# A change to a kernel

A Trainium2 kernel in raw Bass. Each change is traced through the code before it is run; then its result is given, and at the end why.

## The inputs

From the reference program:

~~~python
kernel_name = 'mk_macaron_d4_jaxref_r8_278f67'
~~~

The reference program's inputs, by name, type and shape:

~~~text
L0_attn_x: float32 [1, 2048, 128]
L0_attn_Wq: float32 [128, 1024]
L0_attn_Wk: float32 [128, 256]
L0_attn_Wv: float32 [128, 256]
L0_attn_Wconv: float32 [1536, 4]
L0_attn_Wa: float32 [128, 16]
L0_attn_Walpha: float32 [128, 16]
L0_attn_Wb: float32 [128, 4]
L0_attn_A_log: float32 [16]
L0_attn_dt_bias: float32 [16]
L0_attn_norm_w: float32 [64]
L0_attn_Wo: float32 [1024, 128]
L0_ffn_router_w: float32 [8, 128]
L0_ffn_router_b: float32 [8]
L0_ffn_expert_w: float32 [8, 128, 128]
L0_ffn_expert_b: float32 [8, 128]
L1_attn_W_in: float32 [128, 384]
L1_attn_b_in: float32 [384]
L1_attn_W_out: float32 [128, 128]
L1_attn_b_out: float32 [128]
L1_ffn_rw1: float32 [128, 128]
L1_ffn_rb1: float32 [128]
L1_ffn_rw2: float32 [128, 8]
L1_ffn_rb2: float32 [8]
L1_ffn_we1: float32 [8, 128, 512]
L1_ffn_be1: float32 [8, 512]
L1_ffn_we2: float32 [8, 512, 128]
L1_ffn_be2: float32 [8, 128]
L2_attn_guidance_trajectories: float32 [64, 128]
L2_ffn_router_gate: float32 [8, 128]
L2_ffn_w_gate: float32 [8, 512, 128]
L2_ffn_router_up: float32 [8, 128]
L2_ffn_w_up: float32 [8, 512, 128]
L2_ffn_router_down: float32 [8, 512]
L2_ffn_w_down: float32 [8, 128, 512]
L3_attn_a: float32 [128]
L3_attn_b: float32 [128]
L3_attn_w_out: float32 [128, 128]
L3_attn_b_out: float32 [128]
L3_ffn_router_w: float32 [128, 16]
L3_ffn_wg_r: float32 [16, 128, 32]
L3_ffn_wu_r: float32 [16, 128, 32]
L3_ffn_wd_r: float32 [16, 32, 128]
L3_ffn_wg_s: float32 [2, 128, 64]
L3_ffn_wu_s: float32 [2, 128, 64]
L3_ffn_wd_s: float32 [2, 64, 128]
~~~

## The kernel

This version passes the check below. Parts that the changes do not touch are left out, as marked.

~~~python
import numpy as np
import concourse.bass as bass
from concourse import mybir
from contextlib import ExitStack
F32 = mybir.dt.float32
BF16 = mybir.dt.bfloat16
ACT = mybir.ActivationFunctionType
ALU = mybir.AluOpType
AX = mybir.AxisListType
P = 128
D = 128
T = 2048
TB = 512
NB = T // TB
TPB = TB // P
# ... lines 16 to 20 left out
        self.sem, self.start = sem, LEAD
    def at(self, n):
        return n + (self.start + 1)
class Later:
    def __init__(self, counter, by):
        self.counter, self.by, self.sem = counter, by, counter.sem
    def at(self, n):
        return self.counter.at(n + self.by)
# ... lines 29 to 34 left out
        self.bank = [psum[:, b * TB:(b + 1) * TB] for b in range(8)]
# ... lines 36 to 60 left out
class Norm:
    def __init__(self, k, st, xn, left=0, apart=False, variance_bank=1, early=False, later=0, centre_bank=0, ln="ln"):
        self.k, self.xn, self.left, self.early = k, xn, left, early
        self.bank0, self.bank1, self.ln = k.bank[centre_bank], k.bank[variance_bank], ln
        self.square, self.sd = st("ln_square", [P, TB]), st("ln_sd", [P, P])
# ... lines 66 to 68 left out
        self.variance = Later(k.counter(ln + "_variance"), later)
        self.deviation = Later(k.counter(ln + "_deviation"), later)
        self.inverted = Later(k.counter(ln + "_inverted"), later)
        self.spread = Later(k.counter(ln + "_spread"), later)
# ... lines 73 to 80 left out
    def pe_centre(self, pe, n):
        if self.early:
            pe.wait_ge(self.copied.sem, self.copied.at(n - 1))
        else:
            pe.wait_ge(self.normed.sem, self.normed.at(n - 1))
        pe.matmul(self.bank0[:, :], self.k.centre[:, :], self.k.x[:, bass.ts(n, TB)],
                  start=True, stop=True).then_inc(self.centred.sem, 1)
    def act_square(self, act, n):
        act.wait_ge(self.centred.sem, self.centred.at(n))
        act.activation(self.square[:, :], self.bank0[:, :], ACT.Square).then_inc(self.squared.sem, 1)
        copy = act.activation(self.here(n) if self.apart is None else self.apart[:, :], self.bank0[:, :], ACT.Copy)
        if self.early:
            copy.then_inc(self.copied.sem, 1)
    def pe_variance(self, pe, n):
        if self.early:
            pe.wait_ge(self.normed.sem, self.normed.at(n - 1))
        pe.wait_ge(self.squared.sem, self.squared.at(n))
        for j in range(TPB):
            mm = pe.matmul(self.bank1[32 * j:32 * j + 32, 0:P], self.k.mean[:, 0:32], self.square[:, j * P:(j + 1) * P],
                           start=True, stop=True)
        mm.then_inc(self.variance.sem, 1)
    def act_deviation(self, act, n):
        act.wait_ge(self.variance.sem, self.variance.at(n))
        act.activation(self.sd[:, :], self.bank1[:, 0:P], ACT.Sqrt,
                       bias=self.k.ln_eps[:, :]).then_inc(self.deviation.sem, 1)
    def dve_invert(self, dve, n):
        dve.wait_ge(self.deviation.sem, self.deviation.at(n))
        dve.reciprocal(self.sd[:, :], self.sd[:, :]).then_inc(self.inverted.sem, 1)
    def pe_spread(self, pe, n):
        pe.wait_ge(self.inverted.sem, self.inverted.at(n))
        for j in range(TPB):
            mm = pe.matmul(self.bank1[:, j * P:(j + 1) * P], self.k.ident[:, 32 * j:32 * j + 1].to_broadcast([P, P]),
                           self.sd[:, :], start=True, stop=True)
        mm.then_inc(self.spread.sem, 1)
    def dve_norm(self, dve, n, scale=None):
        dve.wait_ge(self.spread.sem, self.spread.at(n))
        here = self.here(n) if self.apart is None else self.xn[:, :]
        centred = here if self.apart is None else self.apart[:, :]
        if scale is None:
            last = dve.tensor_tensor(here, self.bank1[:, :], centred, ALU.mult)
        else:
            last = dve.scalar_tensor_tensor(here, self.bank1[:, :], scale, centred, ALU.mult, ALU.mult)
        last.then_inc(self.normed.sem, 1)
class Route:
    def __init__(self, k, st, name, experts, routers, topk, denominator, rows, bias=None, later=0, bank=1):
        self.k, self.E, self.R, self.topk, self.denominator, self.bias = k, experts, routers, topk, denominator, bias
        self.rows, self.bank1 = rows, k.bank[bank]
        W = self.W = experts * routers
        G = self.G = TPB * routers
# ... lines 130 to 164 left out
    def dve_choose(self, dve, n):
        k, E, G, W, g = self.k, self.E, self.G, self.W, self.by_group
# ... lines 167 to 196 left out
    def dve_weigh(self, dve, n):
        E, G, W, g = self.E, self.G, self.W, self.by_group
# ... lines 199 to 238 left out
class Ahead:
    def __init__(self, k, st, stage, w, loaded, xn=None, banks=(1,), later=NB, scratch=None, norm_later=NB, centre_bank=0, bank=1):
        self.k, self.stage, self.w, self.loaded, self.route = k, stage, w, loaded, None
        self.xn = k.xn if xn is None else xn
        self.norm = Norm(k, st, self.xn, variance_bank=banks[0], later=norm_later, early=(stage == "A1"),
                         centre_bank=centre_bank)
        self.second = Norm(k, st, self.xn, variance_bank=banks[1], later=norm_later, centre_bank=centre_bank) if len(banks) > 1 else None
        self.scale = w["b"] if stage == "A3" else None
# ... lines 247 to 254 left out
    def pe(self, pe, step, n=0):
        if step == "centre":
            self.norm.pe_centre(pe, n)
        elif step == "variance":
            self.norm.pe_variance(pe, n)
        elif step == "spread":
            self.norm.pe_spread(pe, n)
        elif self.route is None:
            return
        elif step == "hidden" and self.stage == "L1":
            pe.wait_ge(self.k.loaded, self.loaded)
            pe.wait_ge(self.norm.normed.sem, self.norm.normed.at(0))
            pe.matmul(self.k.bank[1][:, :], self.w["rw1"], self.xn[:, 0:TB], start=True, stop=True).then_inc(self.r_pre.sem, 1)
        elif step == "logits" and self.stage == "L1":
            pe.wait_ge(self.r_hid.sem, self.r_hid.at(0))
            pe.matmul(self.k.bank[1][0:8, :], self.w["rw2"], self.hidden[:, :], start=True, stop=True).then_inc(self.route.logits.sem, 1)
        elif step == "logits":
            pe.wait_ge(self.k.loaded, self.loaded)
            pe.wait_ge(self.norm.normed.sem, self.norm.normed.at(0))
            pe.matmul(self.route.bank1[0:self.route.W, :], self.w["router_gate_up" if self.stage == "L2" else "router"],
                      self.xn[:, 0:TB], start=True, stop=True).then_inc(self.route.logits.sem, 1)
        elif step == "by_token":
            self.route.pe_by_token(pe, 0)
        elif step == "turn":
            self.route.pe_turn_back(pe, 0)
    def act(self, act, step, n=0):
        if step == "square":
            self.norm.act_square(act, n)
        elif step == "deviation":
            self.norm.act_deviation(act, n)
        elif self.route is None:
            return
        elif step == "hidden" and self.stage == "L1":
            act.wait_ge(self.r_pre.sem, self.r_pre.at(0))
            act.activation(self.hidden[:, :], self.k.bank[1][:, :], ACT.Silu, bias=self.w["rb1"]).then_inc(self.r_hid.sem, 1)
        elif step == "logits":
            self.route.act_logits_out(act, 0)
        elif step == "exp":
            self.route.act_exp(act, 0)
        elif step == "rows":
            self.route.act_rows(act, 0)
    def dve(self, dve, step, n=0):
        if step == "invert":
            self.norm.dve_invert(dve, n)
        elif step == "norm":
            self.norm.dve_norm(dve, n, scale=self.scale)
        elif self.route is None:
            return
        elif step == "choose":
            self.route.dve_choose(dve, 0)
        elif step == "weigh":
            self.route.dve_weigh(dve, 0)
def two_ahead(eng, main, steps, route_step, norm_step, begun=False, norm_after=None, route_after=None):
    if not begun:
        for step in range(steps):
            norm_step(0, step)
        for step in range(steps):
# ... lines 312 to 314 left out
        for step in range(steps):
# ... lines 316 to 337 left out
def top1_ffn(k, w, loads=(), follows=None):
    nc, E = k.nc, 8
    with ExitStack() as s:
        st = lambda name, shape, dt=F32: s.enter_context(nc.sbuf_tensor(k.fresh(name), shape, dt))
        xn = k.xn
        rows = k.rows
        scaled = st("scaled", [P, 2, TB])
        norm = Norm(k, st, xn, variance_bank=5)
        route = Route(k, st, "route", E, 1, 1, "all", rows, bias=w["router_b"])
        spread, scale, used = (k.counter(x) for x in ("spread", "scaled", "expert_used"))
        y_ready, x_done = k.counter("y_ready"), k.counter("x_done")
# ... lines 349 to 351 left out
        ahead = follows(k, st, later=NB, banks=(5,)) if follows else None
        @block.tensor
        def _(pe):
            def logits(n):
# ... lines 356 to 394 left out
            def norm_after(step):
                ahead.pe(pe, {0: 'centre', 2: 'variance', 5: 'spread'}.get(step))
            def route_after(step):
                ahead.pe(pe, {0: 'hidden', 1: 'logits', 2: 'by_token', 7: 'turn'}.get(step))
            two_ahead(pe, expert, E, route_step, norm_step,
                      norm_after=norm_after if ahead else None, route_after=route_after if ahead else None)
        @block.scalar
        def _(act):
# ... lines 403 to 414 left out
            def norm_after(step):
                ahead.act(act, {0: 'square', 2: 'deviation'}.get(step))
            def route_after(step):
                ahead.act(act, {0: 'hidden', 1: 'logits', 4: 'exp', 7: 'rows'}.get(step))
            two_ahead(act, lambda n, e: None, E, route_step, norm_step,
                      norm_after=norm_after if ahead else None, route_after=route_after if ahead else None)
        @block.vector
        def _(dve):
# ... lines 423 to 439 left out
            def add_to_x(n):
                dve.wait_ge(y_ready.sem, y_ready.at(n))
                xb = k.x[:, bass.ts(n, TB)]
                dve.scalar_tensor_tensor(xb, bank_y[:, :], 0.5, xb, ALU.mult, ALU.add).then_inc(x_done.sem, 1)
            def norm_after(step):
                ahead.dve(dve, {4: 'invert', 6: 'norm'}.get(step))
            def route_after(step):
                ahead.dve(dve, {3: 'choose', 5: 'weigh'}.get(step))
            two_ahead(dve, expert, E, route_step, norm_step,
                      norm_after=norm_after if ahead else None, route_after=route_after if ahead else None)
# ... lines 450 to 452 left out
def top2_silu_ffn(k, w, loads=(), begun=False, follows=None):
    nc, E, C = k.nc, 8, 4
    with ExitStack() as s:
        st = lambda name, shape, dt=F32: s.enter_context(nc.sbuf_tensor(k.fresh(name), shape, dt))
        xn = k.xn
        rows = k.rows
# ... lines 459 to 462 left out
        norm = Norm(k, st, xn)
        route = Route(k, st, "route", E, 1, 2, "chosen", rows, bias=w["rb2"])
        spread, spread_out = k.counter("spread"), k.counter("spread_out")
        r_pre, r_hid = k.counter("router_pre"), k.counter("router_hidden")
        pre, act_done = k.counter("hidden_pre"), k.counter("hidden_done")
        y_ready, x_done = k.counter("y_ready"), k.counter("x_done")
        block = s.enter_context(nc.Block())
        load_meanwhile(k, block, loads)
        ahead = follows(k, st, later=NB) if follows else None
# ... lines 472 to 578 left out
        def _(dve):
# ... lines 580 to 587 left out
            def expert(n, e):
                xb = k.x[:, bass.ts(n, TB)]
# ... lines 590 to 597 left out
                dve.scalar_tensor_tensor(xb, weighted[:, :], 0.5, xb, ALU.mult,
                                         ALU.add).then_inc(x_done.sem, 1)
# ... lines 600 to 618 left out
def top2_linear_ffn(k, w, loads=(), begun=False, follows=None):
    nc, E, C = k.nc, 8, 4
    with ExitStack() as s:
        st = lambda name, shape, dt=F32: s.enter_context(nc.sbuf_tensor(k.fresh(name), shape, dt))
        xn = k.xn
        rows = k.rows
# ... lines 625 to 630 left out
        norm = Norm(k, st, xn)
        route = Route(k, st, "route", E, 2, 2, "chosen", rows)
        down_route = Route(k, st, "down_route", E, 1, 2, "chosen", down_rows)
        spread, scale = k.counter("spread"), k.counter("scaled")
# ... lines 635 to 637 left out
        y_ready, x_done = k.counter("y_ready"), k.counter("x_done")
        block = s.enter_context(nc.Block())
        load_meanwhile(k, block, loads)
        ahead = follows(k, st, later=0, banks=(1, 2)) if follows else None
# ... lines 642 to 644 left out
        def _(pe):
            def prepare(n, step):
# ... lines 647 to 655 left out
                elif step == 3:
                    pe.wait_ge(norm.normed.sem, norm.normed.at(n))
                    pe.matmul(k.bank[1][0:2 * E, :], w["router_gate_up"], xn[:, bass.ts(n, TB)],
                              start=True, stop=True).then_inc(route.logits.sem, 1)
# ... lines 660 to 663 left out
            def put_weights(n, i):
                pe.wait_ge(scale.sem, scale.at(n * (2 * E) + i - 2))
                if i == 0:
                    pe.wait_ge(route.rows_ready.sem, route.rows_ready.at(n))
                pe.matmul(k.bank[2 + i % 2][:, :], k.selector[2 * E][:, i, :], rows[:, bass.ts(n, TB)],
                          start=True, stop=True).then_inc(spread.sem, 1)
            def gate(n, h):
# ... lines 671 to 673 left out
                for e in range(h % 2 * 4, h % 2 * 4 + 4):
                    if c == 0:
                        pe.wait_ge(scale.sem, scale.at(n * (2 * E) + e))
# ... lines 677 to 682 left out
            def up(n, h):
                c = h // 2
                if h % 2 == 0:
                    pe.wait_ge(inter_ready.sem, inter_ready.at(n * C + c - 2))
                    if c < 2 and n > 1:
                        pe.wait_ge(x_done.sem, x_done.at((n - 2) * E + (E - 1)))
                for e in range(h % 2 * 4, h % 2 * 4 + 4):
                    if c == 0:
                        pe.wait_ge(scale.sem, scale.at(n * (2 * E) + (E + e)))
# ... lines 692 to 695 left out
            def down(n, e, during):
                pe.wait_ge(down_spread_out.sem, down_spread_out.at(n * E + e - 1))
                if e == 0:
                    pe.wait_ge(norm.normed.sem, norm.normed.at(min(during + 1, NB - 1)))
                    if ahead and during == NB - 1:
                        pe.wait_ge(ahead.second.normed.sem, ahead.second.normed.at(1))
# ... lines 702 to 705 left out
                pe.wait_ge(x_done.sem, x_done.at(n * E + e - 2))
# ... lines 707 to 710 left out
            def down_prepare(n, step):
                if step == 0:
# ... lines 713 to 720 left out
                    mm.then_inc(down_route.logits.sem, 1)
# ... lines 722 to 729 left out
            for n in range(NB):
# ... lines 731 to 745 left out
                for h in range(2 * C):
                    up(n, h)
                    if n == NB - 1 and ahead:
                        if h == 1:
                            pe.wait_ge(scale.sem, scale.at(NB * 2 * E - 1))
# ... lines 751 to 767 left out
        def _(act):
# ... lines 769 to 772 left out
            def down(n, e):
                act.wait_ge(down_spread.sem, down_spread.at(n * E + e))
                act.wait_ge(x_done.sem, x_done.at(n * E + e - 2))
                act.activation(weight[:, e % 2, :], k.bank[0][:, :], ACT.Copy).then_inc(down_spread_out.sem, 1)
# ... lines 777 to 828 left out
        def _(dve):
            def scale_input(n, i):
# ... lines 831 to 834 left out
                dve.wait_ge(spread.sem, spread.at(n * (2 * E) + i))
                dve.tensor_tensor(scaled[:, i, :], xn[:, bass.ts(n, TB)], k.bank[2 + i % 2][:, :],
                                  ALU.mult).then_inc(scale.sem, 1)
# ... lines 838 to 844 left out
            def down(n, e):
                xb = k.x[:, bass.ts(n, TB)]
# ... lines 847 to 851 left out
                dve.scalar_tensor_tensor(xb, weighted[:, :], 0.5, xb, ALU.mult, ALU.add).then_inc(x_done.sem, 1)
# ... lines 853 to 903 left out
def shared_routed_ffn(k, w, loads=(), begun=False, follows=None):
    nc, E, C = k.nc, 16, 4
    with ExitStack() as s:
        st = lambda name, shape, dt=F32: s.enter_context(nc.sbuf_tensor(k.fresh(name), shape, dt))
        xn = k.xn
        rows = k.rows
# ... lines 910 to 912 left out
        norm = Norm(k, st, xn, variance_bank=7)
        route = Route(k, st, "wide_route", E, 1, 2, "chosen+1e-9", rows)
        spread = k.counter("spread")
        gate_ready, up_ready, gate_silu, inter_ready = (
            k.counter(x) for x in ("gate_ready", "up_ready", "gate_silu", "inter_ready"))
        used, y_ready, x_done = k.counter("expert_used"), k.counter("y_ready"), k.counter("x_done")
# ... lines 919 to 922 left out
        ahead = follows(k, st, later=0, banks=(7,)) if follows else None
        @block.tensor
        def _(pe):
# ... lines 926 to 932 left out
            def route_step(n, step):
                if step == 0:
                    pe.wait_ge(norm.normed.sem, norm.normed.at(n))
                    pe.matmul(k.bank[1][0:E, :], w["router"], xn[:, bass.ts(n, TB)],
                              start=True, stop=True).then_inc(route.logits.sem, 1)
# ... lines 938 to 941 left out
            def gate_up(n, c):
# ... lines 943 to 949 left out
                if c < C:
                    pe.matmul(k.bank[2][:, :], k.chunk_selector[:, c, :], rows[:, bass.ts(n, TB)],
                              start=True, stop=True).then_inc(spread.sem, 1)
                pe.matmul(k.bank[6][:, :], w["up"][:, c, :], xn[:, bass.ts(n, TB)],
                          start=True, stop=True).then_inc(up_ready.sem, 1)
            def down(n, c):
                pe.wait_ge(inter_ready.sem, inter_ready.at(n * C1 + c))
                if c == 0:
                    pe.wait_ge(x_done.sem, x_done.at(n - 1))
# ... lines 959 to 961 left out
            def chunk(n, c):
                if c == C1:
                    return
                gate_up(n, c)
                if c > 0:
                    down(n, c - 1)
# ... lines 968 to 976 stand in the diff
                if step == 0:
                    norm.act_square(act, n)
                elif step == 1:
                    norm.act_deviation(act, n)
# ... lines 981 to 987 left out
            def chunk(n, c):
                if c == C1:
                    return
                i = n * C1 + c
                act.wait_ge(gate_ready.sem, gate_ready.at(i))
# ... lines 993 to 1001 stand in the diff
                if step == 2:
                    norm.dve_invert(dve, n)
                elif step == 4:
                    norm.dve_norm(dve, n)
# ... lines 1006 to 1010 left out
            def chunk(n, c):
                if c == C1:
                    return add_to_x(n)
# ... lines 1014 to 1017 left out
                if c < C:
                    dve.tensor_tensor(product[:, :], gated[:, c % 2, :], k.bank[6][:, :], ALU.mult)
                    dve.drain()
                    dve.wait_ge(spread.sem, spread.at(n * C + c))
# ... lines 1022 to 1024 left out
                    dve.tensor_tensor(hidden[:, c % 2, :], gated[:, c % 2, :], k.bank[6][:, :],
                                      ALU.mult).then_inc(inter_ready.sem, 1)
            def add_to_x(n):
                dve.wait_ge(used.sem, used.at(n * C1 + C))
# ... lines 1029 to 1103 stand in the diff
        st = Carve(k.big_upper)
        xn = st("xn", [P, NT, V])
        parts = st("parts", [P, NT, V + 1])
        mixed = st("mixed", [P, NT, V])
        columns = lambda name: st(name, [P, NT])
        var, rstd, mag_sq, mag, floor, inv, along, weight, blend, total = (columns(x) for x in (
            "variance", "rstd", "mag_square", "mag", "mag_floor", "mag_inverse", "dot_scale", "own_scale", "guide_scale", "total"))
# ... lines 1111 to 1113 left out
        guide_turned = junk_st("guide_turned", [P, G])
        guide_mean = junk_st("guide_mean", [G, 1])
        guide_size = junk_st("guide_size", [G, 1])
        guide_unit = junk_st("guide_unit", [G, P])
        guided = junk_st("guided", [G, NB, TB])
        names = ("win_guide_size", "win_guide_unit", "win_guide_turned", "win_guide_ready", "win_centred", "win_projected",
                 "win_deviation", "win_xn", "win_diffed", "win_mag", "win_parts", "win_dot_scale", "win_weight", "win_exp",
                 "win_values", "win_summed", "win_scaled", "win_mixed", "win_guided", "win_guided_out", "win_out", "win_done")
        (guide_sized, guide_united, guide_turn, guide_ready, centred, projected, deviation, xn_ready, diffed, mag_ready,
# ... lines 1123 to 1129 stand in the diff
            return b * TPB + t
        def of(t, b):
            return t[:, b * TPB:(b + 1) * TPB]
        @block.tensor
        def _(pe):
            def centre(b):
                pe.wait_ge(xn_ready.sem, xn_ready.at(b - 2))
                for t in range(TPB):
                    mm = pe.matmul(two_banks(b)[:, t, 0:P], k.x[:, tile(b, t) * P:(tile(b, t) + 1) * P], k.centre[:, :],
                                   start=True, stop=True)
                mm.then_inc(centred.sem, 1)
            def project(b):
                if b == 0:
                    pe.wait_ge(guide_ready.sem, guide_ready.at(0))
                pe.wait_ge(deviation.sem, deviation.at(b))
                for t in range(TPB):
                    mm = pe.matmul(two_banks(b)[:, t, P:V], k.x[:, tile(b, t) * P:(tile(b, t) + 1) * P], guide_turned[:, :],
                                   start=True, stop=True)
                mm.then_inc(projected.sem, 1)
            def differ(b):
                pe.wait_ge(xn_ready.sem, xn_ready.at(b))
                pe.wait_ge(parts_ready.sem, parts_ready.at(b - 2))
                for t in range(TPB):
                    i = tile(b, t)
                    mm = pe.matmul(two_banks(b, 2)[:, t, 0:V], w["step"], xn[:, i, :], start=True, stop=(i == 0))
                    if i > 0:
                        mm = pe.matmul(two_banks(b, 2)[:, t, 0:V], w["step_over"], xn[:, i - 1, :], start=False, stop=True)
                mm.then_inc(diffed.sem, 1)
            def window_sums(b):
                pe.wait_ge(values_ready.sem, values_ready.at(b))
                if b > 1:
                    pe.wait_ge(mixed_ready.sem, mixed_ready.at(b - 2))
                for t in range(TPB):
                    i = tile(b, t)
                    mm = pe.matmul(two_banks(b)[:, t, 0:V + 1], w["band_first"] if i == 0 else w["band"], parts[:, i, :],
                                   start=True, stop=(i == 0))
                    if i > 0:
                        mm = pe.matmul(two_banks(b)[:, t, 0:V + 1], w["band_over"], parts[:, i - 1, :], start=False, stop=True)
# ... lines 1168 to 1184 stand in the diff
            centre(1)
            pe.wait_ge(guide_united.sem, guide_united.at(0))
            pe.matmul(k.bank[4][:, 0:G], guide_unit[:, :], k.ident[0:G, 0:G], start=True, stop=True).then_inc(guide_turn.sem, 1)
            project(0)
            project(1)
            for b in range(NB):
                if b + 2 < NB:
                    centre(b + 2)
                differ(b)
                if b + 2 < NB:
# ... lines 1195 to 1218 stand in the diff
            act.drain()
            act.activation(guide_size[:, :], guide_size[:, :], ACT.Sqrt).then_inc(guide_sized.sem, 1)
            def deviate(b):
# ... lines 1222 to 1226 left out
                act.activation(of(rstd, b), of(var, b), ACT.Sqrt, scale=1.0 / D, bias=k.ln_eps[:, :]).then_inc(deviation.sem, 1)
# ... lines 1228 to 1234 left out
            def exponentials(b):
                for t in range(TPB):
                    i = tile(b, t)
                    last = act.activation(parts[:, i, P:V], parts[:, i, P:V], ACT.Exp, scale=along[:, i:i + 1],
                                          accum_out=total[:, i:i + 1])
                last.then_inc(exped.sem, 1)
            def mix(b):
                act.wait_ge(sum_ready.sem, sum_ready.at(b))
                for t in range(TPB):
                    i = tile(b, t)
                    last = act.activation(mixed[:, i, :], two_banks(b)[:, t, 0:V], ACT.Copy, scale=wsum[:, i:i + 1])
# ... lines 1246 to 1252 stand in the diff
                if b + 2 < NB:
                    deviate(b + 2)
                magnitude(b)
            act.drain()
            act.activation(parts[:, :, V:V + 1].rearrange("p t o -> p (t o)"), mag[:, :], ACT.Tanh, scale=2.0).then_inc(weight_ready.sem, 1)
            act.wait_ge(scale_ready.sem, scale_ready.at(0))
# ... lines 1259 to 1275 stand in the diff
            dve.drain()
            dve.tensor_scalar(guide_mean[:, :], guide_mean[:, :], -1.0 / D, None, ALU.mult)
            dve.wait_ge(guide_sized.sem, guide_sized.at(0))
# ... lines 1279 to 1284 left out
            dve.tensor_scalar(guide_unit[:, :], w["guide_rows"], guide_mean[:, :], guide_size[:, :],
                              ALU.add, ALU.mult).then_inc(guide_united.sem, 1)
            def normalise(b):
                dve.wait_ge(deviation.sem, deviation.at(b))
# ... lines 1289 to 1295 left out
            def keep_parts(b):
                dve.wait_ge(diffed.sem, diffed.at(b))
                dve.tensor_copy(parts[:, b * TPB:(b + 1) * TPB, 0:V], two_banks(b, 2)[:, :, 0:V]).then_inc(parts_ready.sem, 1)
            def values(b):
# ... lines 1300 to 1305 left out
                dve.scalar_tensor_tensor(of(blend, b), of(total, b), 0.4, parts[:, b * TPB:(b + 1) * TPB, V], ALU.mult, ALU.mult)
                dve.drain()
                for t in range(TPB):
                    i = tile(b, t)
                    last = dve.tensor_scalar(parts[:, i, P:V], parts[:, i, P:V], blend[:, i:i + 1], None, ALU.mult)
                last.then_inc(values_ready.sem, 1)
            def invert_sums(b):
                dve.wait_ge(summed.sem, summed.at(b))
                dve.tensor_scalar(of(wsum, b), two_banks(b)[:, :, V], 1e-8, None, ALU.max)
                dve.drain()
                dve.reciprocal(of(wsum, b), of(wsum, b)).then_inc(sum_ready.sem, 1)
# ... lines 1317 to 1323 stand in the diff
            normalise(1)
            for b in range(NB):
                keep_parts(b)
# ... lines 1327 to 1343 left out
            dve.scalar_tensor_tensor(weight[:, :], inv[:, :], 0.6, parts[:, :, V], ALU.mult, ALU.mult)
            dve.drain()
            for b in range(NB):
# ... lines 1347 to 1362 stand in the diff
    nc = k.nc
    HEADS, HD, GH = 16, 8, 4
    GROUPS, KT, QB = HEADS // GH, T // P, NB
# ... lines 1366 to 1374 left out
    with ExitStack() as s:
        st = lambda name, shape, dt=F32: s.enter_context(nc.sbuf_tensor(k.fresh(name), shape, dt))
# ... lines 1377 to 1387 left out
        norm = Norm(k, early, xn, early=True)
# ... lines 1389 to 1420 left out
        ahead = follows(k, Carve(k.first[:, 0:T // 2]), later=0, scratch=Carve(k.first[:, T:])) if follows else None
# ... lines 1422 to 1427 left out
        with nc.Block() as block:
            @block.sync
            def _(sp):
# ... lines 1431 to 1486 left out
                def spread_inverse(i):
# ... lines 1488 to 1492 left out
                    for h in range(GH):
                        sp.dma_start(by_sum[32 * h:32 * h + HD, :],
                                     inverse_rows[h:h + 1, :].to_broadcast([HD, TB])).then_inc(inverse_back.sem, 16)
# ... lines 1496 to 1584 left out
            def _(pe):
# ... lines 1586 to 1655 left out
                def project(i, before):
                    pe.wait_ge(normalised.sem, normalised.at(i))
                    pe.wait_ge(row_max.sem, row_max.at(before))
                    pe.matmul(k.bank[7][:, :], w["out"][:, i // QB * D:(i // QB + 1) * D], sums[:, i % 2, :],
                              start=True, stop=True).then_inc(y_ready.sem, 1)
# ... lines 1661 to 1679 left out
                for i in range(STEPS):
                    for m in range(TILES_OF):
# ... lines 1682 to 1688 left out
                        if h == 2:
                            if kt == PROJECT_AT + 1 and more:
                                if i > 0:
                                    pe.wait_ge(x_done.sem, x_done.at(i - 1))
# ... lines 1693 to 1771 left out
            def _(dve):
# ... lines 1773 to 1787 left out
                def invert(i):
                    dve.wait_ge(sums_dealt.sem, dma(sums_dealt, i + 1))
                    dve.reciprocal(inverse[:, :], inverse[:, :]).then_inc(inverted.sem, 1)
                def add_to_x(i):
                    dve.wait_ge(y_ready.sem, y_ready.at(i))
                    xb = k.x[:, i % QB * TB:(i % QB + 1) * TB]
                    if i // QB < GROUPS - 1:
                        last = dve.tensor_tensor(xb, k.bank[7][:, :], xb, ALU.add)
                    else:
                        last = dve.scalar_tensor_tensor(xb, k.bank[7][:, :], w["out_bias"], xb, ALU.add, ALU.add)
                    last.then_inc(x_done.sem, 1)
# ... lines 1799 to 1834 left out
CH = 128
NCH = T // CH
# ... lines 1837 to 1842 left out
GATES = 40
def project_and_convolve(k, w, scratch, by_head):
    nc = k.nc
    TILES, KTILE = 12, 8
    st = Carve(k.big_high)
    xn = st("xn", [P, 3 + TB])
    norm = Norm(k, st, xn[:, 3:], apart=True)
# ... lines 1850 to 1865 left out
    banks = [k.bank[b] for b in (2, 3)]
# ... lines 1867 to 1881 left out
    with nc.Block() as block:
# ... lines 1883 to 1931 left out
        def _(act):
            def copy(n, j):
# ... lines 1934 to 1940 left out
                act.activation(acc[:, s, :], banks[s][:, :], ACT.Copy,
                               scale=w["conv"][:, 4 * j + 3:4 * j + 4]).then_inc(copied.sem, 1)
# ... lines 1943 to 2082 left out
def run_chunks(k, w, scratch, by_head):
    nc = k.nc
    G, R, HD, PAIRS = 4, 4, 64, 2
    since_rows, step_rows = by_head
    st = Carve(k.big_high)
# ... lines 2088 to 2092 left out
    decay = [k.probs[:, b * 2048:(b + 1) * 2048].rearrange("p (g r t) -> p g r t", g=G, r=R) for b in range(2)]
# ... lines 2094 to 2110 left out
     o_turned, oT_ready, y_ready, x_done) = (k.counter(n) for n in names)
# ... lines 2112 to 2123 left out
    with nc.Block() as block:
# ... lines 2125 to 2157 left out
        def _(pe):
# ... lines 2159 to 2231 left out
            def project(c):
                pe.wait_ge(oT_ready.sem, oT_ready.at(c * 2 + 1))
                for i in range(8):
                    mm = pe.matmul(k.bank[7][:, 0:CH], w["out"][:, i, :], oT[:, i, :], start=(i == 0), stop=(i == 7))
                mm.then_inc(y_ready.sem, 1)
# ... lines 2237 to 2268 left out
        def _(act):
# ... lines 2270 to 2283 left out
            def deviation(c):
                act.wait_ge(var_ready.sem, var_ready.at(c))
                act.activation(o_var[:, :, :, :], o_var[:, :, :, :], ACT.Sqrt).then_inc(sd_ready.sem, 1)
            def oT_copies(c):
                act.wait_ge(y_ready.sem, y_ready.at(c - 1))
                for p in range(PAIRS):
                    act.wait_ge(o_turned.sem, o_turned.at(c * 2 + p))
                    act.activation(flat(oT[:, 4 * p:4 * p + 4, :]), k.bank[7 - p][:, :], ACT.Copy,
                                   scale=w["norm_w"]).then_inc(oT_ready.sem, 1)
# ... lines 2293 to 2353 left out
        def _(dve):
            def scan_decays(c, b, gs):
                dve.wait_ge(steps_here.sem, all_of(steps_here, c))
                dve.wait_ge(kd_ready.sem, kd_ready.at(c * 2 - 3))
                for g in gs:
                    dve.tensor_tensor_scan(flat(decay[b][:, g, :, :]), steps[b][:, g, :], flat(own_step[:, :, :]), 0.0,
                                           ALU.mult, ALU.add).then_inc(decay_made.sem, 1)
            def mask_scores(c, b, u):
                if u == 0:
                    dve.drain()
                for g in range(G):
# ... lines 2365 to 2368 left out
                    dve.scalar_tensor_tensor(flat(scores[(b + u) % 2][:, g, :, :]), k.bank[g][:, :], gates[b][:, 20 + g:21 + g],
                                             flat(decay[b][:, g, :, :]), ALU.mult, ALU.mult).then_inc(masked.sem, 1)
            def next_x(c, b, u):
                for p in range(PAIRS):
                    dve.wait_ge(u_made.sem, u_made.at(c * 6 + (2 * u + p)))
                    dve.scalar_tensor_tensor(flat(x_new[:, p, :, :]), k.bank[4 + p][:, :], -0.25,
                                             flat(qkv[b][:, 4 * p:4 * p + 4, :]), ALU.mult, ALU.add).then_inc(x_ready.sem, 1)
# ... lines 2376 to 2387 left out
            def add_state(c, b):
                for p in range(PAIRS):
# ... lines 2390 to 2392 left out
                    add = k.bank[7 - p][:, :].rearrange("q (r v f) -> q r v f", r=R, v=2)
                    for half, rows in enumerate(halves):
                        dve.tensor_tensor(new[rows, :, half, :], add[rows, :, 0, :], new[rows, :, half, :], ALU.add)
                    dve.tensor_tensor(new[:, :, 2, :], add[:, :, 1, :], new[:, :, 2, :], ALU.add).then_inc(state_ready.sem, 1)
            def variance(c):
# ... lines 2398 to 2407 left out
                dve.tensor_scalar(o_var[:, :, :, :], o_var[:, :, :, :], 1e-6, None, ALU.add).then_inc(var_ready.sem, 1)
# ... lines 2409 to 2417 left out
            def add_to_x(c):
                dve.wait_ge(y_ready.sem, y_ready.at(c))
                xb = k.x[:, bass.ts(c, CH)]
                dve.tensor_tensor(xb, k.bank[7][:, 0:CH], xb, ALU.add).then_inc(x_done.sem, 1)
# ... lines 2422 to 2583 left out
    where, at = {}, 0
# ... lines 2585 to 2589 left out
        rows, a, b = where[name]
# ... lines 2591 to 2598 left out
def build(nc, dram, where, x_in, x_out, stages=STAGES):
    with ExitStack() as stack:
# ... lines 2601 to 2605 left out
        second = k.sbuf("w_gates_or_A1_or_A2", [P, max(NCH * GATES, width["A1"], width["A2"])])
        resident.update(A0=first[:, 0:width["A0"]], L3=first[:, 0:width["L3"]],
                        A3=first[:, width["L3"]:width["L3"] + width["A3"]],
                        A1=second[:, 0:width["A1"]], A2=second[:, 0:width["A2"]])
# ... lines 2610 to 2627 left out
        k.centre, k.mean, k.ident, k.ln_eps = (piece("const", n) for n in ("centre", "mean", "ident", "ln_eps"))
# ... lines 2629 to 2635 left out
        k.rows = k.sbuf("rows", [P, T], BF16)
# ... lines 2637 to 2679 left out
        L0 = {n: piece("L0", n) for n in where["L0"]}
        L0["expert_w"] = L0["expert_w"].rearrange("d (e o) -> d e o", o=D)
        L1 = {n: piece("L1", n) for n in where["L1"]}
        L1["we1"] = L1["we1"].rearrange("d (e c h) -> d e c h", c=4, h=P)
        L1["we2"] = L1["we2"].rearrange("h (e c d) -> h e c d", c=4, d=D)
        L2 = {n: piece("L2", n) for n in where["L2"]}
# ... lines 2686 to 2689 left out
        L3 = {n: piece("L3", n) for n in where["L3"]}
# ... lines 2691 to 2697 left out
        A1 = {n: piece("A1", n) for n in where["A1"]}
# ... lines 2699 to 2702 left out
        A3 = {n: piece("A3", n) for n in where["A3"]}
        A2 = {n: piece("A2", n) for n in where["A2"]}
        load = lambda *groups: [(resident[g][:, :], dram[g]) for g in groups]
        weights = {"L0": L0, "A0": A0, "L1": L1, "A1": A1, "L2": L2, "A2": A2, "L3": L3, "A3": A3}
        normed_to = {"A1": k.xn[:, :], "A3": k.big_upper[:, 0:T]}
        def next_one(name):
            return lambda kit, st, **more: Ahead(kit, st, name, weights[name], 16 * kit.loads, xn=normed_to.get(name), **more)
        begun = False
# ... lines 2711 to 2717 stand in the diff
            elif name == "A0":
                gated_kernel_attention(k, A0, scratch0, by_head0)
            elif name == "L1":
                top2_silu_ffn(k, L1, loads, begun, follows)
            elif name == "A1":
                softmax_attention(k, A1, scratch, follows)
# ... lines 2724 to 2734 stand in the diff
            def _(sp):
                sp.dma_start(x_out, k.x[:, :]).then_inc(stored, 16)
                sp.wait_ge(stored, 16)
# ... lines 2738 to 2749 left out
~~~

## The check

Each version is built for the chip and then run in the instruction-level simulator with its race detector on. The run must end, and the outputs must be finite and agree with the reference within bounds. A version can fail by a data race, a semaphore race, a deadlock, NaN or inf, wrong values, a read of memory that it has not written, or a refusal by the build. The simulator fills memory that was never written with NaN and refuses most reads of bytes that still belong to an earlier tile.

## Change 1, to the kernel above

~~~diff
--- before.py
+++ after.py
@@ -968,9 +968,19 @@
                 if c == C:
                     down(n, C)
             def norm_after(step):
-                ahead.pe(pe, {0: 'centre', 1: 'variance', 3: 'spread'}.get(step))
+                if step == 3:
+                    ahead.pe(pe, "centre", 1)
+                elif step == 4:
+                    ahead.pe(pe, "variance", 1)
+                else:
+                    ahead.pe(pe, ("centre", "variance", "spread")[step])
+            def route_after(step):
+                if step == 0:
+                    ahead.pe(pe, "spread", 1)
+                elif step < 4:
+                    ahead.pe(pe, (None, "centre", "variance", "spread")[step], 2)
             two_ahead(pe, chunk, C1, route_step, norm_step, begun=begun,
-                      norm_after=norm_after if ahead else None)
+                      norm_after=norm_after if ahead else None, route_after=route_after if ahead else None)
         @block.scalar
         def _(act):
             def norm_step(n, step):
@@ -993,9 +1003,11 @@
                 act.wait_ge(inter_ready.sem, inter_ready.at(i - (1 if c == 0 else 2)))
                 act.activation(gated[:, c % 2, :], k.bank[4 + c % 2][:, :], ACT.Silu).then_inc(gate_silu.sem, 1)
             def norm_after(step):
-                ahead.act(act, {0: 'square', 1: 'deviation'}.get(step))
+                ahead.act(act, {0: "square", 1: "deviation", 3: "square", 4: "deviation"}.get(step), step // 3)
+            def route_after(step):
+                ahead.act(act, {1: "square", 2: "deviation"}.get(step), 2)
             two_ahead(act, chunk, C1, route_step, norm_step, begun=begun,
-                      norm_after=norm_after if ahead else None)
+                      norm_after=norm_after if ahead else None, route_after=route_after if ahead else None)
         @block.vector
         def _(dve):
             def norm_step(n, step):
@@ -1029,75 +1041,99 @@
                 xb = k.x[:, bass.ts(n, TB)]
                 dve.scalar_tensor_tensor(xb, bank_y[:, :], 0.5, xb, ALU.mult, ALU.add).then_inc(x_done.sem, 1)
             def norm_after(step):
-                ahead.dve(dve, {2: 'invert', 4: 'norm'}.get(step))
+                ahead.dve(dve, {1: "invert", 2: "norm", 4: "invert"}.get(step), step // 3)
+            def route_after(step):
+                if step == 0:
+                    ahead.dve(dve, "norm", 1)
+                ahead.dve(dve, {2: "invert", 3: "norm"}.get(step), 2)
             two_ahead(dve, chunk, C1, route_step, norm_step, begun=begun,
-                      norm_after=norm_after if ahead else None)
+                      norm_after=norm_after if ahead else None, route_after=route_after if ahead else None)
     norm.passed()
     route.passed()
     k.passed({"spread": NB * C, "gate_ready": NB * C1, "up_ready": NB * C1, "gate_silu": NB * C1,
               "inter_ready": NB * C1, "expert_used": NB * C1, "x_done": NB})
-def scan_attention(k, w, begun=False):
+def scan_attention(k, w, follows):
     nc = k.nc
     with ExitStack() as s:
         st = Carve(k.big_upper)
         driven = st("driven", [P, T])
         y = st("y", [P, T + 1])
         decay = st("decay", [P, 1])
-        norm = Norm(k, st, driven)
+        norm = Norm(k, st, driven, variance_bank=5)
         tanh_done, scanned = k.counter("scan_input"), k.counter("scanned")
         y_ready, x_done = k.counter("y_ready"), k.counter("x_done")
         block = s.enter_context(nc.Block())
+        ahead = follows(k, st, later=0, banks=(7, 7), centre_bank=3)
         @block.tensor
         def _(pe):
             def project(n):
                 pe.wait_ge(scanned.sem, scanned.at(n))
-                pe.wait_ge(x_done.sem, x_done.at(n - 1))
-                pe.matmul(k.bank[2][:, :], w["w_out"], y[:, bass.ds(n * TB + 1, TB)],
+                pe.wait_ge(x_done.sem, x_done.at(n - 2))
+                pe.matmul(k.bank[2 + n % 2 * 4][:, :], w["w_out"], y[:, n * TB + 1:(n + 1) * TB + 1],
                           start=True, stop=True).then_inc(y_ready.sem, 1)
-            if not begun:
-                norm.pe_centre(pe, 0)
-                norm.pe_variance(pe, 0)
-                norm.pe_spread(pe, 0)
-            with pe.Fori(0, NB - 1) as n:
-                norm.pe_centre(pe, n + 1)
-                norm.pe_variance(pe, n + 1)
-                norm.pe_spread(pe, n + 1)
-                project(n)
-            project(NB - 1)
+            norm.pe_centre(pe, 3)
+            project(0)
+            norm.pe_variance(pe, 3)
+            project(1)
+            norm.pe_spread(pe, 3)
+            pe.wait_ge(x_done.sem, x_done.at(0))
+            ahead.pe(pe, "centre")
+            project(2)
+            ahead.pe(pe, "variance")
+            ahead.pe(pe, "spread")
+            project(3)
+            ahead.pe(pe, "logits")
+            ahead.pe(pe, "by_token")
+            ahead.second.pe_centre(pe, 1)
+            ahead.second.pe_variance(pe, 1)
+            ahead.second.pe_spread(pe, 1)
+            ahead.pe(pe, "turn")
         @block.scalar
         def _(act):
             act.activation(decay[:, :], w["a"], ACT.Tanh).then_inc(tanh_done.sem, 1)
             act.preload_act_table_set("sqrt_and_others")
-            with act.Fori(1 if begun else 0, NB) as n:
-                norm.act_square(act, n)
-                norm.act_deviation(act, n)
+            norm.act_square(act, 3)
+            norm.act_deviation(act, 3)
+            ahead.act(act, "square")
+            ahead.act(act, "deviation")
+            ahead.act(act, "logits")
+            ahead.second.act_square(act, 1)
+            ahead.second.act_deviation(act, 1)
+            ahead.act(act, "exp")
+            ahead.act(act, "rows")
         @block.vector
         def _(dve):
-            dve.memset(y[:, 0:1], 0.0)
-            dve.wait_ge(tanh_done.sem, tanh_done.at(0))
-            if not begun:
-                norm.dve_invert(dve, 0)
-                norm.dve_norm(dve, 0, scale=w["b"])
             def scan(n):
                 dve.drain()
-                dve.tensor_tensor_scan(y[:, bass.ds(n * TB + 1, TB)], decay[:, 0:1].to_broadcast([P, TB]),
-                                       driven[:, bass.ts(n, TB)], y[:, bass.ds(n * TB, 1)],
+                dve.tensor_tensor_scan(y[:, n * TB + 1:(n + 1) * TB + 1], decay[:, 0:1].to_broadcast([P, TB]),
+                                       driven[:, n * TB:(n + 1) * TB], y[:, n * TB:n * TB + 1],
                                        ALU.mult, ALU.add).then_inc(scanned.sem, 1)
             def add_to_x(n):
                 dve.wait_ge(y_ready.sem, y_ready.at(n))
-                xb = k.x[:, bass.ts(n, TB)]
-                dve.scalar_tensor_tensor(xb, k.bank[2][:, :], w["b_out"], xb, ALU.add,
+                xb = k.x[:, n * TB:(n + 1) * TB]
+                dve.scalar_tensor_tensor(xb, k.bank[2 + n % 2 * 4][:, :], w["b_out"], xb, ALU.add,
                                          ALU.add).then_inc(x_done.sem, 1)
-            with dve.Fori(0, NB - 1) as n:
-                norm.dve_invert(dve, n + 1)
-                scan(n)
-                norm.dve_norm(dve, n + 1, scale=w["b"])
-                add_to_x(n)
-            scan(NB - 1)
-            add_to_x(NB - 1)
+            dve.memset(y[:, 0:1], 0.0)
+            dve.wait_ge(tanh_done.sem, tanh_done.at(0))
+            scan(0)
+            scan(1)
+            add_to_x(0)
+            norm.dve_invert(dve, 3)
+            add_to_x(1)
+            scan(2)
+            norm.dve_norm(dve, 3, scale=w["b"])
+            scan(3)
+            ahead.dve(dve, "invert")
+            ahead.dve(dve, "norm")
+            add_to_x(2)
+            add_to_x(3)
+            ahead.dve(dve, "choose")
+            ahead.second.dve_invert(dve, 1)
+            ahead.dve(dve, "weigh")
+            ahead.second.dve_norm(dve, 1)
     norm.passed()
     k.passed({"scan_input": 1, "scanned": NB, "y_ready": NB, "x_done": NB})
-def window_attention(k, w, follows=None):
+def window_attention(k, w):
     nc, G, NT = k.nc, 64, T // P
     V = P + G
     with ExitStack() as s:
@@ -1123,7 +1159,6 @@
          parts_ready, scale_ready, weight_ready, exped, values_ready, summed, sum_ready, mixed_ready, guided_made, guided_out,
          out_ready, done) = (k.counter(x) for x in names)
         block = s.enter_context(nc.Block())
-        ahead = follows(k, st, later=0, norm_later=0, banks=(7,), centre_bank=6, bank=7)
         def two_banks(b, at=0):
             return k.two_banks[at + b % 2].rearrange("p (t c) -> p t c", t=TPB)
         def tile(b, t):
@@ -1168,17 +1203,17 @@
                 mm.then_inc(summed.sem, 1)
             def turn(b):
                 pe.wait_ge(mixed_ready.sem, mixed_ready.at(b))
-                pe.wait_ge(guided_out.sem, guided_out.at(b - 1))
+                pe.wait_ge(guided_out.sem, guided_out.at(b - 2))
                 for t in range(TPB):
-                    mm = pe.matmul(k.bank[5][0:G, t * P:(t + 1) * P], mixed[:, tile(b, t), P:V], k.ident[:, :],
+                    mm = pe.matmul(k.bank[5 + b % 2 * 2][0:G, t * P:(t + 1) * P], mixed[:, tile(b, t), P:V], k.ident[:, :],
                                    start=True, stop=True)
                 mm.then_inc(guided_made.sem, 1)
             def add_up(b):
                 pe.wait_ge(guided_out.sem, guided_out.at(b))
-                pe.wait_ge(done.sem, done.at(b - 1))
-                pe.matmul(k.bank[4][:, :], w["guide_rows"], guided[:, b, :], start=True, stop=False)
+                pe.wait_ge(done.sem, done.at(b - 2))
+                pe.matmul(k.bank[4 + b % 2 * 2][:, :], w["guide_rows"], guided[:, b, :], start=True, stop=False)
                 for t in range(TPB):
-                    mm = pe.matmul(k.bank[4][:, t * P:(t + 1) * P], mixed[:, tile(b, t), 0:P], k.ident[:, :],
+                    mm = pe.matmul(k.bank[4 + b % 2 * 2][:, t * P:(t + 1) * P], mixed[:, tile(b, t), 0:P], k.ident[:, :],
                                    start=False, stop=(t == TPB - 1))
                 mm.then_inc(out_ready.sem, 1)
             centre(0)
@@ -1195,24 +1230,13 @@
                     project(b + 2)
             pe.wait_ge(parts_ready.sem, parts_ready.at(NB - 1))
             window_sums(0)
-            window_sums(1)
-            turn(0)
-            window_sums(2)
-            add_up(0)
-            turn(1)
-            pe.wait_ge(done.sem, done.at(0))
-            ahead.pe(pe, "centre")
-            window_sums(3)
-            add_up(1)
-            turn(2)
-            ahead.pe(pe, "variance")
-            add_up(2)
-            ahead.pe(pe, "spread")
-            turn(3)
-            ahead.pe(pe, "logits")
-            add_up(3)
-            ahead.pe(pe, "by_token")
-            ahead.pe(pe, "turn")
+            for b in range(NB):
+                if b + 1 < NB:
+                    window_sums(b + 1)
+                turn(b)
+                if b > 0:
+                    add_up(b - 1)
+            add_up(NB - 1)
         @block.scalar
         def _(act):
             act.activation(guide_unit[:, :], w["guide_rows"], ACT.Square, accum_out=guide_size[:, :])
@@ -1246,7 +1270,7 @@
                 last.then_inc(mixed_ready.sem, 1)
             def guide_out(b):
                 act.wait_ge(guided_made.sem, guided_made.at(b))
-                act.activation(guided[:, b, :], k.bank[5][0:G, :], ACT.Copy).then_inc(guided_out.sem, 1)
+                act.activation(guided[:, b, :], k.bank[5 + b % 2 * 2][0:G, :], ACT.Copy).then_inc(guided_out.sem, 1)
             deviate(0)
             deviate(1)
             for b in range(NB):
@@ -1259,17 +1283,10 @@
             for b in range(NB):
                 exponentials(b)
             mix(0)
-            mix(1)
-            guide_out(0)
-            mix(2)
-            guide_out(1)
-            ahead.act(act, "square")
-            mix(3)
-            guide_out(2)
-            ahead.act(act, "deviation")
-            guide_out(3)
-            for step in ("logits", "exp", "rows"):
-                ahead.act(act, step)
+            for b in range(NB):
+                if b + 1 < NB:
+                    mix(b + 1)
+                guide_out(b)
         @block.vector
         def _(dve):
             dve.tensor_reduce(guide_mean[:, :], w["guide_rows"], AX.X, ALU.add)
@@ -1317,7 +1334,7 @@
             def add_to_x(b):
                 dve.wait_ge(out_ready.sem, out_ready.at(b))
                 xb = k.x[:, b * TB:(b + 1) * TB]
-                dve.tensor_tensor(xb, k.bank[4][:, :], xb, ALU.add).then_inc(done.sem, 1)
+                dve.tensor_tensor(xb, k.bank[4 + b % 2 * 2][:, :], xb, ALU.add).then_inc(done.sem, 1)
             dve.wait_ge(guide_turn.sem, guide_turn.at(0))
             dve.tensor_copy(guide_turned[:, :], k.bank[4][:, 0:G]).then_inc(guide_ready.sem, 1)
             normalise(0)
@@ -1347,16 +1364,10 @@
                 values(b)
                 if b > 1:
                     invert_sums(b - 2)
-            invert_sums(2)
-            add_to_x(0)
-            invert_sums(3)
-            add_to_x(1)
-            ahead.dve(dve, "invert")
-            add_to_x(2)
-            ahead.dve(dve, "norm")
-            add_to_x(3)
-            ahead.dve(dve, "choose")
-            ahead.dve(dve, "weigh")
+            invert_sums(NB - 2)
+            invert_sums(NB - 1)
+            for b in range(NB):
+                add_to_x(b)
     once = ("win_guide_size", "win_guide_unit", "win_guide_turned", "win_guide_ready", "win_dot_scale", "win_weight")
     k.passed({x: 1 if x in once else NB for x in names})
 def softmax_attention(k, w, scratch, follows=None):
@@ -2711,7 +2722,7 @@
         for i, (name, groups) in enumerate(stages):
             loads = load(*groups)
             after = stages[i + 1][0] if i + 1 < len(stages) else None
-            hosts = {"L0": ("L1",), "L1": ("A1", "L2"), "A1": ("L1",), "L2": ("L3",), "A2": ("L2",), "L3": ("A3",)}
+            hosts = {"L0": ("L1",), "L1": ("A1", "L2"), "A1": ("L1",), "L2": ("L3",), "A3": ("L3",), "L3": ("A3",)}
             follows = next_one(after) if after in hosts.get(name, ()) else None
             if name == "L0":
                 top1_ffn(k, L0, loads, follows)
@@ -2724,11 +2735,11 @@
             elif name == "L2":
                 top2_linear_ffn(k, L2, loads, begun, follows)
             elif name == "A2":
-                window_attention(k, A2, follows)
+                window_attention(k, A2)
             elif name == "L3":
                 shared_routed_ffn(k, L3, loads, begun, follows)
             elif name == "A3":
-                scan_attention(k, A3, begun)
+                scan_attention(k, A3, follows)
             begun = follows is not None
         with nc.Block() as block:
             @block.sync
~~~

### Trace

1. The hunks in order.
   - L3 (`shared_routed_ffn`) PE: the hosted A3 norm covers blocks 0, 1 and 2 instead of block 0; banks 0 and 7.
   - L3 ACT and DVE: matching steps, plus a `route_after`.
   - `scan_attention`: `follows` replaces `begun`; variance bank 5; a hosted L3 with `banks=(7, 7), centre_bank=3`; `Fori` unrolled; y alternates banks 2 and 6.
   - `window_attention`: the hosted L2 is removed; `turn` uses banks 5/7 and `add_up` uses 4/6, with `at(b - 2)` waits.
   - `build`: `hosts` loses A2 and gains A3→L3; call signatures change.

2. Order of hosted steps in L3. `two_ahead` gets `steps` = C1 = 5 (chunks 0..C, C = 4). Its body is left out, but the names and old uses fit `norm_after` at n = 2 and `route_after` at n = 3. PE at n=2: centre 0, variance 0, spread 0, centre 1, variance 1. At n=3: spread 1, centre 2, variance 2, spread 2. The tuple index `("centre", "variance", "spread")[step]` sees only 0, 1, 2. ACT: `step // 3` gives 0 for steps 0 and 1, and 1 for steps 3 and 4. For `None`, `Ahead.act` falls to `elif self.route is None: return`, since A3 has no router step. DVE: invert 0, norm 0, invert 1 at steps 1, 2, 4; then norm 1, invert 2, norm 2 at n=3 steps 0, 2, 3.

3. Are the x blocks final when read? Centre 0 at n=2 follows `down(1, 0)`, which waited `x_done.at(0)`. Centre 1, at step 3, follows `down(2, 0)` inside `chunk(2, 1)`, which waited `x_done.at(1)`. Centre 2, at n=3 step 1, comes after `chunk(3, 1)` if main runs first; `down(3, 0)` there waits `x_done.at(2)`. The call order inside a step is left out. If the hook ran first, centre 2 still waits `normed.at(1)`, incremented by a DVE norm issued after `add_to_x(2)` on a queue that the Trainium skill's ScalarE/VectorE text calls strict FIFO. No unordered read is shown.

4. Does the tighter hosted chain hang? n=2: DVE step 1 invert waits for ACT step 1 deviation, which waits for PE step 1 variance, which needs ACT step 0 square. PE step 2 spread waits DVE step 1; DVE step 2 norm waits PE step 2; PE step 3 centre 1 waits that norm. PE step 4 runs `down(n, C)` first, needing `inter_ready` from DVE chunk 4, which DVE issues before invert 1. At n=3, DVE step 0 norm waits PE step 0 spread; PE step 1 centre 2 waits it; ACT steps 1 and 2, DVE step 2, PE step 3 and DVE step 3 follow. Each printed wait goes to an equal or earlier step; no cycle.

5. Reuse inside the hosted norm. Variance 1 rewrites bank 7 only after centre 1 waited `normed.at(0)`, so DVE is done with it. `square` is rewritten by ACT after its deviation 0 waited variance 0. `sd` is rewritten at deviation 1, after variance 1, which follows spread 0 on PE; the Trainium skill's TensorE page says matmuls complete in program order. Centre output in bank 0 was read by ACT before deviation 0. Closed.

6. Counters between stages. Ahead's `norm_later` is NB, so L3 leaves `normed` at the NB + 3 mark while `norm.passed()` presumably moves the start by NB. A3 then runs only block 3: `norm.pe_centre(pe, 3)` waits `normed.at(2)`, already reached. Blocks 0..2 of `driven` are first in `Carve(k.big_upper)`, the same bytes as `normed_to["A3"] = k.big_upper[:, 0:T]`. A3 thus totals NB norms, and its own hosted L3 adds NB offset, blocks 0 and 1. The L2 host also gives L3 two norms (`banks=(1, 2)`, `ahead.second.normed.at(1)`) and the route of block 0, so the begun state matches.

7. A3 by hand. DVE: memset, scan 0, scan 1, add 0, invert 3, add 1, scan 2, norm 3, scan 3, ahead invert and norm, add 2, add 3, choose, second invert, weigh, second norm. PE: centre 3, project 0 (bank 2), variance 3, project 1 (bank 6), spread 3, wait x 0, ahead centre, project 2, variance, spread, project 3, logits, by_token, second centre/variance/spread, turn.
   - invert 3 needs variance 3, after project 0, which needs scan 0. Good.
   - norm 3 needs spread 3, after project 1 (scan 1). Good.
   - Ahead centre waits `normed.at(-1)` with NB added, which is block 3's norm, done before scan 3. Project 2 needs scan 2 and `x_done.at(0)`. Good.
   - Ahead invert and norm need variance and spread behind project 2; neither needs add 2. Project 3 needs scan 3 and `x_done.at(1)`. Good.

8. Could the route and the second norm wait on each other? ACT: logits, second square, second deviation, exp, rows. By_token needs ACT logits. Second centre needs `normed.at(0)`; variance needs second square, which ACT reaches after logits. Second deviation needs that variance. Exp may wait for choose, which DVE issues before second invert; if choose instead waited exp, ACT still reaches exp without DVE. Weigh follows exp; spread needs second invert, ahead of weigh; turn needs weigh; rows needs turn. No cycle in either reading.

9. Banks in A3: 0 centre, 5 variance, 2/6 y, 3 and 7 hosted, 1 route by default. Project 2 rewrites bank 2 after `x_done.at(0)`, project 3 bank 6 after `x_done.at(1)`. Second centre rewrites bank 3 after normed 0, and reads x block 1, final by the `x_done.at(1)` wait of project 3. Block 0 has its explicit wait. Banks used inside `pe_by_token` and `pe_turn_back` are left out.

10. Scan data. `y[:, n*TB:n*TB+1]` is the memset column or the last column of the previous scan; `dve.drain()` precedes every scan, covering norm 3 into scan 3 too. The last slice ends at 2049, the width of `y`. L3's hosted output goes to `k.xn` and `k.rows`, neither used by A3's printed lines; the old A2 host wrote `k.xn` while its own data sat in `big_upper`.

11. Space in `big_upper`: A3 needs 2048 + 2049 + 1 + 3·640 = 6018 words plus the route's. A2 already carves at least 3072 + 3088 + 3072 + 160 = 9392 there, formerly with a hosted norm and route as well. The route's size is left out, but the margin is wide.

12. A2's new tail. PE: sums 0, sums 1, turn 0, sums 2, turn 1, add_up 0, sums 3, turn 2, add_up 1, turn 3, add_up 2, add_up 3. ACT: mix 0, mix 1, out 0, mix 2, out 1, mix 3, out 2, out 3. DVE: invert 2, invert 3, adds. Sums 2 needs mix 0; sums 3 needs mix 1; mix 2 needs invert 2. Add_up 2 needs `done.at(0)`, after invert 3, whose sums 3 were issued earlier. Turn 2 rewrites bank 5 after `guided_out.at(0)`; add_up 2 rewrites bank 4 after `done.at(0)`. The older use of banks 4–7 by `differ` closes at `parts_ready.at(NB - 1)`. Every removed ahead call goes on all three engines together.

13. L2 after A2 now starts with `begun` false. Its opening lines are left out. The parameter defaults to False, and the weights were loaded for the earlier L2. This is the main unseen path.

14. Weighing: no fault follows from the printed lines. The riskiest new access is centre 2 reading x block 2 during L3's last block, closed by `down`'s `pe.wait_ge(x_done.sem, x_done.at(n - 1))` or by the `normed` wait. The forecast is a pass, with residual risk in the unseen `two_ahead` body, `Carve` and L2's cold start.

Verdict before the run: it passes the check (chance of passing: 77 in 100).

### Result

The version passed the check. It also gave the right result on a Trainium2 chip.

## Why change 1 passed

A near version deadlocked:

~~~text
DeadlockException: Deadlock detected!
simulate(): machine quiescent with 36 timeline(s) still parked — deadlock:
  core 0 I-21302: parked on SemWait { wait: SyncWait { sync_type: semaphore, id: 107, ant_name: Some("ln_normed"), wait_mode: sem_ge_imm, wait_value: Some(44), wait_reg: None }, receive_overhead_ns: 29 }
  core 0 I-21359: parked on SemWait { wait: SyncWait { sync_type: semaphore, id: 100, ant_name: Some("ln_centred"), wait_mode: sem_ge_imm, wait_value: Some(45), wait_reg: None }, receive_overhead_ns: 8 }
[cut]
~~~

From that version to this one:

~~~diff
--- before.py
+++ after.py
@@ -1076,7 +1076,7 @@
             norm.pe_variance(pe, 3)
             project(1)
+            norm.pe_spread(pe, 3)
             pe.wait_ge(x_done.sem, x_done.at(0))
             ahead.pe(pe, "centre")
-            norm.pe_spread(pe, 3)
             project(2)
             ahead.pe(pe, "variance")
~~~

The easiest place to break is the hosted L3's first centre in `scan_attention`. `ahead.pe(pe, "centre")` runs `pe_centre` for block 0, which waits `self.normed.at(n - 1)`. With `norm_later` at its default NB, that value is A3's own fourth norm, block 3. `norm.dve_norm(dve, 3, scale=w["b"])` makes that increment and waits for the `spread` semaphore, raised by `norm.pe_spread(pe, 3)`. So that call must be issued on the TensorE queue before the hosted centre. Here it is: it stands right after `project(1)`.

The near version puts `norm.pe_spread(pe, 3)` after the hosted centre. The centre then holds the queue in front of the matmuls that its own wait depends on. The message fits: one timeline waits for `ln_normed` at 44, likely the hosted centre, and another for `ln_centred` at 45, likely `act_square` of the hosted norm. If both counters start this norm from 44, 44 is the end of A3's four norms and 45 the first hosted centre.

The rule comes from the code's queue order and waits; the message confirms it. On the passing side, `norm.pe_spread(pe, 3)` stands behind `project(1)` and waits for `norm.dve_invert(dve, 3)`, and neither depends on the hosted centre, so this wait does not loop.

The trace in hindsight. The forecast was right. Step 7 decided it: it lists "spread 3, wait x 0, ahead centre" and finds that the hosted centre waits for block 3's norm, which needs spread 3. Step 14 named another access, centre 2 in L3, as the riskiest; the near run shows that the tighter place was in step 7. Steps 2, 3 and 4 rested on the left-out body of `two_ahead`, steps 8 and 9 on left-out route methods, step 11 on the route's size, and step 13 on L2's unseen opening. The simulator pass settles those doubts for the simulator: the calls end in time, the route's waits do not loop, the space suffices and L2's cold start works. The chip's right result is reported separately.

To carry over. When a stage starts the next stage's norm early and both share counters, find which increment the hosted first wait names, and check that every instruction leading to it on the waiting engine's own queue is issued before that wait.
